# A change to a kernel

A Trainium2 kernel in raw Bass. Each change is traced through the code before it is run; then its result is given, and at the end why.

## The inputs

From the reference program:

~~~python
kernel_name = 'mk_seq_preln_d1_jaxref_r2_f092b4'
_drawn_inputs = setup_inputs
def setup_inputs(seed: int=0):
    np.random.seed(seed)
    _w = jnp.asarray
    def _L0_attn_setup():
        import jax, jax.numpy as jnp
        import numpy as np
        import math
        B, L, D, N = (8, 2048, 512, 16)
        key = jax.random.key(seed)
        k1, k2, k3, k4, k5, k6 = jax.random.split(key, 6)
        return {'x': jax.random.normal(k1, (B, L, D), dtype=jnp.float32), 'delta': jax.random.normal(k2, (D, N, 1), dtype=jnp.float32), 'alpha': jax.random.normal(k3, (D, N, 1), dtype=jnp.float32), 'beta': jax.random.normal(k4, (D, N, 1), dtype=jnp.float32), 'gamma': jax.random.normal(k5, (D, N), dtype=jnp.float32), 'omega': jax.random.normal(k6, (D,), dtype=jnp.float32)}
    _L0_attn_in = _L0_attn_setup()
    def _L0_ffn_setup():
        import jax, jax.numpy as jnp
        import numpy as np
        SL, BS, HS = (1024, 4, 512)
        FF = 2048
        E, RANK, TOPK = (8, 64, 2)
        key = jax.random.key(seed)
        ks = jax.random.split(key, 7)
        s = 0.02
        return {'x': jax.random.normal(ks[0], (SL, BS, HS), jnp.float32), 'expert_weights': jax.random.uniform(ks[1], (SL * BS, TOPK), jnp.float32), 'expert_indices': jax.random.randint(ks[2], (SL * BS, TOPK), 0, E).astype(jnp.int32), 'w1_A': jax.random.normal(ks[3], (E * RANK, HS), jnp.float32) * s, 'w1_B': jax.random.normal(ks[4], (E * RANK, FF), jnp.float32) * s, 'w2_A': jax.random.normal(ks[5], (E * RANK, FF), jnp.float32) * s, 'w2_B': jax.random.normal(ks[6], (E * RANK, HS), jnp.float32) * s}
    _L0_ffn_in = _L0_ffn_setup()
    _d = {'L0_attn_x': _L0_attn_in['x'], 'L0_attn_delta': _L0_attn_in['delta'], 'L0_attn_alpha': _L0_attn_in['alpha'], 'L0_attn_beta': _L0_attn_in['beta'], 'L0_attn_gamma': _L0_attn_in['gamma'], 'L0_attn_omega': _L0_attn_in['omega'], 'L0_ffn_expert_weights': _L0_ffn_in['expert_weights'], 'L0_ffn_expert_indices': _L0_ffn_in['expert_indices'], 'L0_ffn_w1_A': _L0_ffn_in['w1_A'], 'L0_ffn_w1_B': _L0_ffn_in['w1_B'], 'L0_ffn_w2_A': _L0_ffn_in['w2_A'], 'L0_ffn_w2_B': _L0_ffn_in['w2_B']}
    _x0 = _d['L0_attn_x']
    _d['L0_attn_x'] = jax.random.normal(jax.random.fold_in(jax.random.key(seed), 1), (8, 4096, 512), dtype=_x0.dtype)
    del _x0
    return _d
def setup_inputs(seed=0):
    import zlib
    import numpy as np
    out = dict(_drawn_inputs(seed))
    spreads = {}
    factors = {'L0_ffn_expert_weights': 8.0,
     'L0_ffn_w1_A': 8.0,
     'L0_ffn_w1_B': 8.0,
     'L0_ffn_w2_A': 8.0,
     'L0_ffn_w2_B': 8.0}
    for name, (base, spread) in spreads.items():
        noise = np.random.default_rng([zlib.crc32(name.encode()), seed]).standard_normal(out[name].shape)
        drawn = base * np.exp(spread * noise) if base else spread * noise
        out[name] = jnp.asarray(drawn.astype(out[name].dtype))
    for name, factor in factors.items():
        out[name] = (out[name] * factor).astype(out[name].dtype)
    return out
~~~

## The kernel

This version passes the check below. Parts that the changes do not touch are left out, as marked.

~~~python
from contextlib import ExitStack
import concourse.bass as bass
from concourse import mybir
F32 = mybir.dt.float32
I32 = mybir.dt.int32
ALU = mybir.AluOpType
ACT = mybir.ActivationFunctionType
AX_X = mybir.AxisListType.X
P = 128
FAR = 1e36
TINY = 1e-30
EPS = 1e-5
def wait(eng, sem, value):
    if isinstance(value, int) and value <= 0:
        return
    eng.wait_ge(sem, value)
def now(eng, *values):
    for v in values:
        if not isinstance(v, int):
            eng.compute_val(v)
def hold(eng, sem, value, met):
    now(eng, value)
    eng.wait_ge(met, 1)
    wait(eng, sem, value)
def build(nc, x, delta, alpha, beta, gamma, omega, ew, ei, w1a, w1b, w2a, w2b, out, ei_experts=8):
    B, L, D = x.shape
    N = gamma.shape[1]
    CH = L // P
    HB = P // CH
    NH = B // HB
    DG = D // P
    R = B * CH
    UC = P // N
    NU = D // UC
    UT = P // UC
    KD = 2 * UC
    NK = D // KD
    SB = KD // 2
    BT = UT // 2
    NT = NH * DG
    NB = NT * BT
    QB = UC // 2
    CR = 2 * P
# ... lines 44 to 49 stand in the diff
    PR = P // PIECES
    YP = CH // PR
    ZR = P // 4
    assert UC == 8 and NH == 2 and HB * NH == B and NL % LBUF == 0
    E = ei_experts
    RANK = w1a.shape[0] // E
    T = ei.shape[0]
    TK = ei.shape[1]
    FF = w1b.shape[1]
    ER = E * RANK
    KC = D // P
    FC = FF // P
# ... lines 62 to 70 left out
    assert T == L and PIECES % 4 == 0
    assert TK * TT == 2 * NK and TT * 4 == P
# ... lines 73 to 75 left out
    o_rows = out.rearrange("b (c s) d -> s (b c) d", s=P)
    o_tok = out.rearrange("b l d -> (b l) d")
    ctx = ExitStack()
    with ctx:
        def sb(name, shape, dt=F32):
            return ctx.enter_context(nc.sbuf_tensor(name, shape, dt))
        def sem(name):
            return ctx.enter_context(nc.semaphore(name))
        taps_d = nc.dram_tensor("taps_d", [NK, SB, P + ZR, 2], F32).ap()
        decay_d = nc.dram_tensor("decay_d", [NK, P, N, KD], F32).ap()
        y_d = nc.dram_tensor("y_d", [T + 1, D], F32).ap()
        slot_d = nc.dram_tensor("slot_d", [SL, 2], F32).ap()
# ... lines 88 to 94 stand in the diff
        far = sb("far", [P, CR + P])
        half = sb("half", [P, 2])
        carry = sb("carry", [P, 2, (UC + 1) * P])
        chunk_s = sb("chunk_s", [P, 2, P])
        shift_s = sb("shift_s", [P, 2, HB, CH])
        state = sb("state", [P, 2, P])
        mean = sb("mean", [P, R])
        var = sb("var", [P, R])
        rstd = sb("rstd", [P, R])
# ... lines 104 to 115 left out
        zero = xn_row[:, D + 2 * NQ * E:D + 2 * NQ * E + 4 * ZR].rearrange("p (a z) -> p a z", a=2)
        o = D + 2 * NQ * E + 4 * ZR
        slot_init = xn_row[0:NSC, o:o + 2 * P].rearrange("c (p w) -> c p w", w=2)
        assert o + 2 * P <= 2 * UC * P
        loadbuf = xb[:, 1].rearrange("p a b -> p (a b)")[:, D * N:].rearrange("p (k r d) -> p k r d", k=LBUF, r=LR)
        decays = xb[:, 1].rearrange("p a b -> p (a b)")[:, 0:D * N].rearrange("p (k n d) -> p k n d", k=NK, n=N)
# ... lines 122 to 135 left out
        wb_row = wb[:].rearrange("p h s m d -> p (h s m d)")
        w1at = wb_row[:, 0:KC * ER].rearrange("p (c r) -> p c r", c=KC)
        assert KC * ER == SB * 2 * P and FF == SB * 2 * P
        tok_x = wide[:].rearrange("p (k h d) -> p k h d", k=2, h=2)
        turned_taps = wide[0:SB // 2, :].rearrange("p (h k i d) -> p h k i d", h=TB, k=2, d=2)
        taps_in = wide[:].rearrange("p (s m) -> p s m", s=SB)
# ... lines 142 to 145 left out
        w1as = dk[:, 0, :].rearrange("p (c r) -> p c r", c=KC)
# ... lines 147 to 191 left out
        s_par = sem("s_par")
        s_om = sem("s_om")
        s_const = sem("s_const")
        s_prep = sem("s_prep")
        s_tap = sem("s_tap")
        s_own = sem("s_own")
        s_exp = sem("s_exp")
        s_cp = sem("s_cp")
# ... lines 200 to 206 stand in the diff
        s_free = sem("s_free")
        s_load2 = [sem(f"s_load2{k}") for k in range(LR2)]
        s_free2 = sem("s_free2")
# ... lines 210 to 216 stand in the diff
        s_low = sem("s_low")
        s_xn = sem("s_xn")
        s_loc = sem("s_loc")
        s_cs = sem("s_cs")
        s_tr = sem("s_tr")
        s_sh = sem("s_sh")
        s_ca = sem("s_ca")
# ... lines 224 to 231 stand in the diff
        s_idx = sem("s_idx")
        s_rt = sem("s_rt")
        s_rp = sem("s_rp")
        s_slot0 = sem("s_slot0")
        s_scat = [sem(f"s_scat{k}") for k in range(SQ)]
        s_sf = sem("s_sf")
        s_slots = sem("s_slots")
        s_wl = sem("s_wl")
# ... lines 240 to 271 left out
        def tile_half(g, i):
            return (i // BT + g) % 2
        xb_row = xb[:].rearrange("p h a b -> p (h a) b")
        def unit_view(eng, g, i, k):
            row = tile_half(g, i) * P
            col = (i % BT) * KD + k * UC
            if not isinstance(i, int):
                row, col = eng.snap(row), eng.snap(col)
            return xb_row[:, bass.ds(row, P), bass.ds(col, UC)]
        def over_tiles(eng, tile, after_rows=None):
# ... lines 282 to 284 left out
            with eng.Fori(2, TT // 2 + 1) as p:
# ... lines 286 to 289 left out
            with eng.Fori(TT // 2 + 1, (NQ - 1) // 2) as p:
# ... lines 291 to 296 left out
        def is_in(q, n):
            return not isinstance(q, int) or q < n
        def expert(eng, q):
            at = q if isinstance(q, int) else eng.snap(q)
            return eng.value_load(t_e[0:1, bass.ds(at, 1)], min_val=0, max_val=E - 1)
        def over_blocks(eng, g, step):
            step(g * NK, True, False)
            with eng.Fori(g * NK + 1, (g + 1) * NK - 1) as i:
                step(i, False, False)
            step((g + 1) * NK - 1, False, True)
        def over_tile_blocks(eng, g, step):
            for t in range(g * DG, (g + 1) * DG):
                step(t * BT, True, False)
                with eng.Fori(t * BT + 1, (t + 1) * BT - 1) as i:
                    step(i, False, False)
                step((t + 1) * BT - 1, False, True)
        def tiles_in(i, g):
            return ((i - g * BT) // BT) * 16 * PIECES
        @block.gpsimd
        def _(pool):
# ... lines 317 to 327 left out
            const(pool.affine_select(out=own[:], in_=own[:], compare_op=ALU.is_ge, fill=0.0,
                                     base=0, pattern=[[-N, UC]], channel_multiplier=1))
            const(pool.affine_select(out=own[:], in_=own[:], compare_op=ALU.is_ge, fill=0.0,
                                     base=N - 1, pattern=[[N, UC]], channel_multiplier=-1))
# ... lines 332 to 335 left out
            const(pool.memset(wb[:, 0, :, :, 0:2 * ZR], 0.0))
            const(pool.memset(near[:], 0.0))
# ... lines 338 to 366 left out
            def keep(n):
                pool.wait_ge(s_load[n % LBUF], 16 * (n // LBUF + 1))
                pool.tensor_copy(xb_row[:, n * LR:(n + 1) * LR, :], loadbuf[:, n % LBUF, :, 0:P]).then_inc(s_keep, 1)
            def send(c):
# ... lines 371 to 374 left out
                pool.indirect_dma_start(
                    out=slot_d, out_offset=bass.IndirectOffsetOnAxis(ap=pos_col[:, c:c + 1], axis=0),
                    in_=row_col[:, 2 * c:2 * c + 2], in_offset=None,
                    bounds_check=SL - 1, oob_is_err=False).then_inc(s_scat[c % SQ], 16)
            def clear(h):
                pool.memset(wb[:, h, :, :, 0:2 * ZR], 0.0).then_inc(s_wz, 1)
            for n in range(NL):
                keep(n)
# ... lines 383 to 395 stand in the diff
                for h in range(2):
                    wait(pool, s_s[2 * (1 - k) + h], 16 * ((q + 1) // 2))
                pool.tensor_copy(pick_s[:, 2 * k:2 * k + 2], slot_s[:, bass.ds(at, 2)]).then_inc(s_pk, 1)
                hold(pool, s_pk, q + 1, s_const)
                for h in range(2):
                    hold(pool, s_ys, 2 * q + h + 1, s_const)
                    pool.indirect_dma_start(
                        out=o_tok[0:T], out_offset=bass.IndirectOffsetOnAxis(ap=pick_s[:, 2 * k + h:2 * k + h + 1], axis=0),
                        in_=route_o[:, 1 - k, h, :], in_offset=None,
                        bounds_check=T - 1, oob_is_err=False, compute_op=ALU.add).then_inc(s_s[2 * k + h], 16)
            def tile_start(i, g):
                return isinstance(i, int) and i % BT == 0 and i != g * NK
            def centres(g):
                def centre(i, first, final):
                    for k in range(2):
                        u = 2 * i + k
                        if k == 0 and tile_start(i, g):
                            place_decays(i)
                        if not (g == 0 and isinstance(i, int) and i < BT):
                            wait(pool, s_x, tiles_in(i, g))
                        wait(pool, s_xn, u - 1)
                        wait(pool, s_st, u - 1)
                        pool.tensor_tensor(cen[:, k, 0:UC // 2].rearrange("p d r -> p r d"),
                                           unit_view(pool, g, i, k)[:, :, 0:UC // 2],
                                           mean[:, g * P:(g + 1) * P][:, :, None].to_broadcast([P, P, UC // 2]),
                                           ALU.subtract).then_inc(s_cen, 1)
                        if g == 1 and first and k == 0:
                            scatter(NQ - 1, 0)
                        if k == 0 and not tile_start(i, g) and not (g == 1 and first):
                            place_decays(i)
                        if g == 0 and first and k == 1:
# ... lines 427 to 437 stand in the diff
            def gather(q, k):
                at = q * 2 if isinstance(q, int) else pool.snap(q * 2)
                wait(pool, s_tt, 2 * (q - 1))
                for h in range(2):
                    wait(pool, s_g[2 * k + h], 16 * (q // 2))
                pool.tensor_copy(pick_g[:, 2 * k:2 * k + 2], slot_g[:, bass.ds(at, 2)]).then_inc(s_pg, 1)
                hold(pool, s_pg, q + 1, s_const)
                for h in range(2):
                    pool.indirect_dma_start(
                        out=tok_x[:, k, h, :], out_offset=None, in_=y_d,
                        in_offset=bass.IndirectOffsetOnAxis(ap=pick_g[:, 2 * k + h:2 * k + h + 1], axis=0),
                        bounds_check=T, oob_is_err=False).then_inc(s_g[2 * k + h], 16)
            def stage_up(q, e):
                col = pool.snap(e * RANK)
                wait(pool, s_a, q)
                pool.tensor_copy(w1as, w1at[:, :, bass.ds(col, RANK)]).then_inc(s_w1, 1)
            def stage_down(q, e, b):
                col = pool.snap(e * RANK)
                wait(pool, s_dn, 4 * (q - 1) + b + 1)
                dst = w2as.rearrange("p (h f) r -> p h f r", h=2)[:, :, 2 * b:2 * b + 2, :]
                src = w2at[:, :, bass.ds(col, RANK)].rearrange("p (h f) r -> p h f r", h=2)[:, :, 2 * b:2 * b + 2, :]
                pool.tensor_copy(dst, src).then_inc(s_w2, 1)
            def tile(q, k, first, rows):
# ... lines 461 to 467 left out
                    pool.wait_ge(s_w1, NQ)
                    clear(0)
                if not first:
                    if isinstance(q, int) and q == 1:
                        pool.wait_ge(s_copy, 64)
                        pool.wait_ge(s_outb, 16 * YP)
                    scatter(q - 1, 1 - k)
                if is_in(q, NQ - 1):
# ... lines 476 to 482 stand in the diff
            e = expert(pool, 0)
            pool.wait_ge(s_wc, FC)
            for b in range(4):
                stage_down(0, e, b)
            pool.wait_ge(s_wc, FC + KC)
            stage_up(0, e)
            over_tiles(pool, tile)
            pool.wait_ge(s_up, 4 * NQ)
            clear(1)
            place_decays(NK)
            pool.wait_ge(s_dn, 4 * NQ)
            pool.wait_ge(s_dv, 2 * DV_STATS)
            centres(1)
        @block.sync
        def _(sp):
            def piece(g, t, j, per=PR):
                v = ((t + g) % 2) * P + j * per, g * P + j * per, (t % DG) * P
                return [a if isinstance(a, int) else sp.snap(a) for a in v]
            def load_tile(g, t, pieces, stored=None, per=PR):
# ... lines 502 to 530 stand in the diff
            sp.dma_start(idx[:], ei.rearrange("(p j) k -> p j k", p=P)).then_inc(s_idx, 16)
            sp.dma_start(wgt[:], ew.rearrange("(p j) k -> p j k", p=P)).then_inc(s_idx, 16)
            for k in range(LBUF):
                sp.dma_start(loadbuf[:, k], x_rows[:, k * LR:(k + 1) * LR, :]).then_inc(s_load[k], 16)
            sp.wait_ge(s_const, 1)
            sp.dma_start(om[0:SB // 2], omega.rearrange("(u s d) -> s u d", d=2, s=SB // 2)).then_inc(s_om, 16)
            sp.wait_ge(s_const, NCONST)
            sp.dma_start(slot_d.rearrange("(c p) w -> c p w", p=P), slot_init).then_inc(s_slot0, 16)
            sp.dma_start(y_d[T:T + 1].rearrange("a (p z) -> (a p) z", z=4 * ZR),
                         zero[0:D // (4 * ZR)].rearrange("p a z -> p (a z)")).then_inc(s_yz, 16)
            sp.dma_start(taps_d.rearrange("k s i d -> (k s) i d")[:, P:P + ZR, :]
                         .rearrange("(a p) i d -> p a (i d)", p=P), zero).then_inc(s_tab, 16)
            with sp.Fori(1, NL // LBUF) as q:
                for k in range(LBUF):
                    at = sp.snap(q * (LBUF * LR) + k * LR)
                    read = (q - 1) * LBUF + k + 1
                    now(sp, read)
                    wait(sp, s_free, read)
                    wait(sp, s_keep, read)
# ... lines 550 to 572 stand in the diff
                    for j in range(2 * PIECES * paced // (BT - 1), 2 * PIECES * (paced + 1) // (BT - 1)):
                        if first and 0 <= j < PIECES:
                            load_tile(g, t + 1, [j])
                        elif not first and 0 <= j < PIECES:
                            store_tile(g, t - 1, [j])
                        elif PIECES <= j < 2 * PIECES and not first and not final:
# ... lines 579 to 586 stand in the diff
                            copy_out(j - 2)
            def copy_out(j):
                rows = slice(j * (T // 4), (j + 1) * (T // 4))
                sp.dma_start(o_tok[rows, 0:(DG - 1) * P], y_d[rows, 0:(DG - 1) * P]).then_inc(s_copy, 16)
            def tiles(g):
                t0 = g * DG
                tile(g, t0, True, False)
                with sp.Fori(t0 + 1, t0 + DG - 1) as t:
                    tile(g, t, False, False)
                tile(g, t0 + DG - 1, False, True)
            tiles(0)
            sp.wait_ge(s_xn, 2 * NK)
# ... lines 599 to 602 left out
            sp.wait_ge(s_ev, UT * DG)
            store_tile(0, DG - 1, range(YP))
            def up_load(q, k):
                row = sp.snap(expert(sp, q) * RANK)
                wait(sp, s_up, 4 * (q - 1))
                for h in range(2):
                    sp.dma_start(w1bs[h * RANK:(h + 1) * RANK, k, :],
                                 w1b[bass.ds(row, RANK), h * (FF // 2):(h + 1) * (FF // 2)]).then_inc(s_wu[k], 16)
            def store_last(j):
                r0, row, d0 = piece(0, DG - 1, j)
                sp.dma_start(o_rows[:, row:row + PR, d0:d0 + P], xb_row[:, r0:r0 + PR, :]).then_inc(s_outb, 16)
# ... lines 614 to 622 left out
            for j in range(YP):
                store_last(j)
            for j in (2, 3):
                copy_out(j)
            for j in range(YP, PIECES):
                up_load(2 + j - YP, j % 2)
                sp.wait_ge(s_outb, 16 * j)
                store_last(j)
            with sp.Fori((2 + PIECES - YP) // 2, (NQ - 1) // 2) as p:
                for k in range(2):
# ... lines 633 to 640 stand in the diff
            sp.wait_ge(s_ev, UT * NT)
            store_tile(1, NT - 1, range(PIECES))
            for k in range(2):
                for h in range(2):
# ... lines 645 to 651 stand in the diff
            act.activation(par[:, 4, :], par[:, 0, :], ACT.Sigmoid).then_inc(s_prep, 1)
            act.activation(par[:, 5, :], par[:, 1, :], ACT.Sigmoid).then_inc(s_prep, 1)
            act.wait_ge(s_prep, 4)
            act.activation(par[:, 7, :], par[:, 6, :], ACT.Ln).then_inc(s_prep, 1)
            act.wait_ge(s_prep, 11)
            def table(i):
                h = i % 2
                wait(act, s_tap, i - 1)
# ... lines 660 to 662 left out
            def table_copied(i):
# ... lines 664 to 666 left out
                act.activation(turned_taps[:, i % TB].rearrange("p k i d -> p k d i"),
                               ps[0:SB // 2, 4 * h, :].rearrange("p (k d i) -> p k d i", k=2, d=2), ACT.Copy)
                act.activation(decays[:, i].rearrange("p n d -> p d n"),
                               ps[:, 4 * h + 1, 0:2 * P].rearrange("p (d n) -> p d n", n=N), ACT.Copy).then_inc(s_cp, 1)
            def table_out(i):
                act.wait_ge(s_cp, i + 1)
                act.dma_start(decay_d[i].rearrange("s n d -> s (n d)"),
                              decays[:, i].rearrange("p n d -> p (n d)")).then_inc(s_dec, 16)
                act.dma_start(taps_d[i, :, 0:P, :].rearrange("(k s) i d -> s k (i d)", k=2),
                              turned_taps[:, i % TB].rearrange("p k i d -> p k (i d)")).then_inc(s_tapd[i % TB], 16)
            act.wait_ge(s_const, NCONST)
            for i in range(NK):
                table(i)
                if i > 0:
                    table_copied(i - 1)
                if i > 1:
                    table_out(i - 2)
            table_copied(NK - 1)
            table_out(NK - 2)
            table_out(NK - 1)
            act.wait_ge(s_tab, 16)
# ... lines 688 to 704 stand in the diff
                    if not isinstance(i, int):
                        col = act.snap(col)
                    wait(act, s_pe, QB * (u - 1))
                    if first and k == 1 and i == NK:
                        for j in range(2):
                            act.wait_ge(s_s[j], 16 * ((NQ + 1) // 2))
                    act.activation(carry[:, k, 0:CR + P], far[:], ACT.Exp, scale=rate[:, bass.ds(col, 1)])\
                       .then_inc(s_ca, 1)
                    wait(act, s_cs, u + 1)
                    wait(act, s_st, u - 1)
                    act.activation(shift_s[:, k, :, 1:CH],
                                   ps[:, QB * k, 2 * P:3 * P]
                                   .rearrange("p (b c) -> p b c", b=HB)[:, :, 0:CH - 1],
                                   ACT.Copy, scale=coef[:, bass.ds(col, 1)]).then_inc(s_sh, 1)
# ... lines 719 to 733 stand in the diff
            def lower(i, k, h):
                taps = wb[:, h, k * QB:(k + 1) * QB]
                wait(act, s_rev, 2 * i + k + 1)
                act.activation(taps[2 * ZR:P, :, :, 2 * ZR:P], taps[0:2 * ZR, :, :, 0:2 * ZR], ACT.Copy)\
                   .then_inc(s_low, 1)
            def reversed_first(g):
                if g == 1:
                    act.wait_ge(s_wz, 2)
# ... lines 742 to 759 stand in the diff
                    act.wait_ge(s_wt, n + 1)
                    act.activation(dst, ps[:, turn_bank(n), :], ACT.Copy).then_inc(s_wc, 1)
            weights_out(0, FC + KC)
            def turned(q):
                for h in range(2):
                    wait(act, s_tt, 2 * q + h + 1)
                    act.activation(tok_t[:, 2 * h:2 * h + 2, :].rearrange("p c t -> p (c t)"), ps[:, 6 + h, :],
                                   ACT.Copy)\
# ... lines 768 to 773 left out
            def load2(n, i, pair):
                at = P + n
                if not isinstance(n, int):
                    at = act.snap(at)
                if i % 2 == 0:
                    wait(act, s_free2, pair - 1)
                act.dma_start(ring2[:, i], x_rows[:, bass.ds(at, 1), :].rearrange("s r d -> s (r d)"))\
                   .then_inc(s_load2[i], 16)
            def tile(q, k, first, rows):
                for b in range(4):
# ... lines 784 to 791 left out
                    if b == 2 and is_in(q, NQ - 1):
                        turned(q + 1)
                if is_in(q, NQ - 2):
                    deviation(q + 2, k)
                    gelu_table()
            deviation(0, 0)
            turned(0)
            deviation(1, 1)
            gelu_table()
            over_tiles(act, tile, lambda: deviations(1))
# ... lines 802 to 808 stand in the diff
            def row_stats(q):
                for k in range(LBUF):
                    wait(dve, s_load[k], 16 * (q + 1))
                    for r in range(LR):
                        at = q * (LBUF * LR) + k * LR + r
                        if not isinstance(q, int):
                            at = dve.snap(at)
                        ins = dve.bn_stats(stats1[:, bass.ds(at, 1), :].rearrange("p a b -> p (a b)"),
                                           loadbuf[:, k, r, :])
                    ins.then_inc(s_free, 1)
            def row_stats_rest():
                with dve.Fori(2, NL // LBUF) as q:
                    row_stats(q)
                dve.wait_ge(s_free, NL)
            def row_stats2(n, i):
                at = n if isinstance(n, int) else dve.snap(n)
                wait(dve, s_load2[i], 16 * (n // LR2 + 1))
                dve.bn_stats(stats2[:, bass.ds(at, 1), :].rearrange("p a b -> p (a b)"), ring2[:, i, :])
            def keep2(q, i):
                at = P + (q - 1) * LR2 + i
                if not isinstance(q, int):
                    at = dve.snap(at)
                if isinstance(q, int):
                    dve.wait_ge(s_outb, 16 * YP)
                else:
                    dve.wait_ge(s_outb, 16 * ((q - 1) // 2 + 1))
                dve.tensor_copy(xb_row[:, bass.ds(at, 2), :],
# ... lines 836 to 864 left out
            dve.tensor_scalar(par[:, 3, :], par[:, 3, :], (1.0 / N) ** 0.5, None, ALU.mult).then_inc(s_prep, 1)
# ... lines 866 to 936 left out
            def centre(g, i, k):
                u = 2 * i + k
                if not (g == 0 and isinstance(i, int) and i < BT):
                    wait(dve, s_x, tiles_in(i, g))
                wait(dve, s_xn, u - 1)
                dve.tensor_tensor(cen[:, k, UC // 2:].rearrange("p d r -> p r d"),
                                  unit_view(dve, g, i, k)[:, :, UC // 2:],
                                  mean[:, g * P:(g + 1) * P][:, :, None].to_broadcast([P, P, UC // 2]),
                                  ALU.subtract).then_inc(s_cend, 1)
# ... lines 946 to 953 left out
            def add(g, i, k):
                u = 2 * i + k
                view = unit_view(dve, g, i, k)
                wait(dve, s_pe, QB * (u + 1))
                view = view.rearrange("p r (b d) -> p r b d", d=2)
                dve.tensor_tensor(view, view, ps[:, QB * k:QB * k + QB, 0:2 * P]
                                  .rearrange("p b (d r) -> p r b d", d=2), ALU.add).then_inc(s_ev, 1)
            def steps(g, i, begin, end):
                last = isinstance(i, int) and i == (g + 1) * NK - 1
                for k in range(2):
                    u = 2 * i + k
                    if not (end and k == 1):
                        stage(g, i if k == 0 else i + 1, 1 - k)
                    if not end:
                        centre(g, i + 1, k)
                    wait(dve, s_sh, u + 1)
                    wait(dve, s_ca, u + 1)
                    wait(dve, s_pe, QB * (u - 1))
                    dve.tensor_tensor_scan(state[:, k, :], carry[:, k, CR:CR + P],
                                           shift_s[:, k].rearrange("p b c -> p (b c)"), 0.0,
                                           ALU.mult, ALU.add).then_inc(s_st, 1)
                    if not (begin and k == 0):
                        add(g, i if k == 1 else i - 1, 1 - k)
                if end:
                    add(g, i, 1)
                    if not last:
                        centre(g, i + 1, 0)
                        stage(g, i + 1, 0)
                        centre(g, i + 1, 1)
            dve.wait_ge(s_keep, NL)
            centre(0, 0, 0)
            stage(0, 0, 0)
            centre(0, 0, 1)
            over_tile_blocks(dve, 0, lambda i, begin, end: steps(0, i, begin, end))
# ... lines 988 to 1016 left out
            def weigh(q, k, h):
                col = 2 * q + h
                col = col if isinstance(col, int) else dve.snap(col)
                wait(dve, s_s[2 * k + h], 16 * (q // 2))
                wait(dve, s_wo, 2 * (q + 1))
                dve.tensor_scalar(route_o[:, 1 - k, h, :], ps[:, 6 + h, :], slot_w[:, bass.ds(col, 1)], None, ALU.mult)\
                   .then_inc(s_ys, 1)
            def stage_out(q):
                col = dve.snap(expert(dve, q) * D)
                wait(dve, s_wo, 2 * q)
                dve.tensor_copy(w2bs, w2bd[:, bass.ds(col, D)]).then_inc(s_w3, 1)
            def tile(q, k, first, rows):
                if not first:
# ... lines 1030 to 1033 left out
                if not first:
# ... lines 1035 to 1039 left out
                if first:
# ... lines 1041 to 1062 left out
            centre(1, NK, 0)
            for h in range(2):
                weigh(NQ - 1, 0, h)
            stage(1, NK, 0)
            centre(1, NK, 1)
            over_tile_blocks(dve, 1, lambda i, begin, end: steps(1, i, begin, end))
        @block.tensor
        def _(pe):
# ... lines 1071 to 1078 left out
            def table(i):
                h = i % 2
                wait(pe, s_cp, i - 1)
                o = ps[0:SB // 2, 4 * h, :].rearrange("p (k d i) -> p k d i", k=2, d=2)
# ... lines 1083 to 1088 left out
                pe.matmul(o[:, :, :, P - 1], ident[:, 0:SB // 2], om[:, 2 * i:2 * i + 2, :],
# ... lines 1090 to 1094 left out
            for i in range(NK):
                table(i)
            pe.wait_ge(s_cp, NK)
            def chunk(i, k, h):
# ... lines 1099 to 1103 left out
                for d in range(2):
                    for b in range(QB):
                        ins = pe.matmul(ps[b * 2 * N:(b + 1) * 2 * N, QB * k, 2 * P:3 * P],
                                        near[:, h, k * QB + b, d:d + 2, :].rearrange("p z n -> p (z n)"),
# ... lines 1108 to 1110 left out
            def local(i, k, h):
                wait(pe, s_low, 2 * i + k + 1)
                for b in (1, 2, 3, 0):
                    if b == 0:
                        wait(pe, s_sh, 2 * i + k + 1)
                    for d in range(2):
                        ins = pe.matmul(ps[:, QB * k + b, d * P:(d + 1) * P], wb[:, h, k * QB + b, d, :],
# ... lines 1118 to 1120 left out
            def between(i, k):
                u = 2 * i + k
                wait(pe, s_st, u + 1)
                for d in range(2):
                    for b in range(QB):
                        rows = slice(b * 2 * N, (b + 1) * 2 * N)
                        ins = pe.matmul(ps[:, QB * k + b, d * P:(d + 1) * P], carry[rows, k, d * P:(d + 1) * P],
# ... lines 1128 to 1130 left out
            def steps(i, h, begin=False):
                for k in range(2):
                    if isinstance(i, int) and i == NK and k == 1:
                        pe.wait_ge(s_ys, 2 * NQ)
                    chunk(i, k, h)
                    if not (begin and k == 0):
                        between(i if k == 1 else i - 1, 1 - k)
                    local(i, k, h)
            def over_halves(g):
                for t in range(g * DG, (g + 1) * DG):
                    steps(t * BT, 0, True)
                    with pe.Fori(t * BT // 2, (t + 1) * BT // 2 - 1) as p:
                        steps(p * 2 + 1, 1)
                        steps(p * 2 + 2, 0)
                    steps((t + 1) * BT - 1, 1)
                    between((t + 1) * BT - 1, 1)
            over_halves(0)
            def turn_weights(n0, n1):
                for n in range(n0, n1):
                    wait(pe, s_wc, n - 3)
                    for m in range(KC):
                        src = load2a[:, m, n * P:(n + 1) * P] if n < FC \
                            else load1a[:, m, (n - FC) * P:(n - FC + 1) * P]
                        ins = pe.transpose(ps[:, turn_bank(n), m * P:(m + 1) * P], src, ident[:])
                    ins.then_inc(s_wt, 1)
            pe.wait_ge(s_ev, UT * DG - 1)
            pe.wait_ge(s_wl, 16 * KC)
            turn_weights(0, FC)
            pe.wait_ge(s_ev, UT * DG)
# ... lines 1160 to 1218 left out
            def tile(q, k, first, rows):
                up(q, k, 0)
                up(q, k, 1)
                if not first:
# ... lines 1223 to 1257 left out
~~~

## The check

Each version is built for the chip and then run in the instruction-level simulator with its race detector on. The run must end, and the outputs must be finite and agree with the reference within bounds. A version can fail by a data race, a semaphore race, a deadlock, NaN or inf, wrong values, a read of memory that it has not written, or a refusal by the build. The simulator fills memory that was never written with NaN and refuses most reads of bytes that still belong to an earlier tile.

## Change 1, to the kernel above

~~~diff
--- before.py
+++ after.py
@@ -44,6 +44,7 @@
     LR = 4
     LBUF = 4
     TB = 4
+    WB = 4
     NL = P // LR
     LR2 = 4
     PIECES = 16
@@ -88,7 +89,7 @@
         xb = sb("xb", [P, 2, P, P])
         wb = sb("wb", [P, 2, SB, 2, P])
         near = sb("near", [P, 2, SB, 3, N])
-        dk = sb("dk", [P, 2, N * KD])
+        dk = sb("dk", [P, WB, N * KD])
         wide = sb("wide", [P, 2 * UC * P])
         cen = sb("cen", [P, 2, UC, P])
         xn = sb("xn", [P, 2, UC, P])
@@ -200,7 +201,7 @@
         s_tab = sem("s_tab")
         s_dec = sem("s_dec")
         s_tapd = [sem(f"s_tapd{k}") for k in range(TB)]
-        s_dk = sem("s_dk")
+        s_dk = [sem(f"s_dk{k}") for k in range(WB)]
         s_wd = sem("s_wd")
         s_keep = sem("s_keep")
         s_load = [sem(f"s_load{k}") for k in range(LBUF)]
@@ -210,7 +211,7 @@
         s_dv = sem("s_dv")
         s_std = sem("s_std")
         s_x = sem("s_x")
-        s_w = [sem(f"s_wk{k}") for k in range(2)]
+        s_w = [sem(f"s_wk{k}") for k in range(WB)]
         s_cen = sem("s_cen")
         s_cend = sem("s_cend")
         s_rev = sem("s_rev")
@@ -224,8 +225,7 @@
         s_st = sem("s_st")
         s_pe = sem("s_pe")
         s_ev = sem("s_ev")
-        s_out = sem("s_out")
-        s_first = sem("s_first")
+        s_put = [sem(f"s_put{k}") for k in range(PIECES)]
         s_wl1 = sem("s_wl1")
         s_outb = sem("s_outb")
         s_copy = sem("s_copy")
@@ -383,13 +383,10 @@
                 if NL // 2 <= n < NL // 2 + SENT:
                     send(n - NL // 2)
             def place_decays(i):
-                h = i % 2
-                if not isinstance(i, int):
-                    h = pool.snap(h)
-                dst = near[:, bass.ds(h, 1)].rearrange("p h s z n -> p (h s) z n")[:, :, 0:3:2, :]
-                src = dk[:, bass.ds(h, 1)].rearrange("p h (n s d) -> p (h s) d n", s=SB, d=2)
+                dst = near[:, i % 2][:, :, 0:3:2, :]
+                src = dk[:, i % WB].rearrange("p (n s d) -> p s d n", s=SB, d=2)
                 wait(pool, s_loc, 2 * (i - 1))
-                wait(pool, s_dk, 16 * (i + 1))
+                wait(pool, s_dk[i % WB], 16 * (i // WB + 1))
                 pool.tensor_copy(dst, src).then_inc(s_wd, 1)
             def scatter(q, k):
                 at = q * 2 if isinstance(q, int) else pool.snap(q * 2)
@@ -427,11 +424,8 @@
                             clear(1)
                         if g == 0 and SENT + u < NSEND:
                             send(SENT + u)
-                if g == 0:
-                    for i in range(NK):
-                        centre(i, i == 0, i == NK - 1)
-                else:
-                    over_tile_blocks(pool, g, lambda i, begin, end: centre(i, isinstance(i, int) and i == NK, end))
+                for i in range(g * NK, (g + 1) * NK):
+                    centre(i, i == g * NK, i == (g + 1) * NK - 1)
             pool.wait_ge(s_keep, NL)
             pool.wait_ge(s_dv, DV_STATS - 1)
             centres(0)
@@ -476,7 +470,8 @@
                     for b in range(1, 4):
                         stage_down(q + 1, e, b)
             pool.wait_ge(s_sf, 4)
-            pool.wait_ge(s_first, 16 * YP * DG)
+            for j in range(YP):
+                pool.wait_ge(s_put[j], 16 * DG)
             pool.wait_ge(s_yz, 16)
             gather(0, 0)
             gather(1, 1)
@@ -502,29 +497,20 @@
                 for j in pieces:
                     r0, row, d0 = piece(g, t, j, per)
                     if stored is not None:
-                        y_done, o_done = stored(j)
-                        wait(sp, s_first, y_done)
-                        wait(sp, s_out, o_done)
+                        wait(sp, s_put[j], 16 * stored(j))
                     sp.dma_start(xb_row[:, bass.ds(r0, per), :], x_rows[:, bass.ds(row, per), bass.ds(d0, P)])\
                       .then_inc(s_x, 16)
             y_rows = y_d[0:T].rearrange("(c s) d -> s c d", s=P)
             def stored(g, t):
-                def until(j):
-                    if g == 1:
-                        return 0, 16 * (PIECES - YP) * (DG - 1) + 16 * PIECES * (t - DG) + 16 * (j + 1)
-                    if j < YP:
-                        return 16 * YP * t + 16 * (j + 1), 0
-                    return 0, 16 * (PIECES - YP) * t + 16 * (j + 1 - YP)
-                return until
+                return lambda j: t + 1 if g == 0 or j < YP else t
             def store_tile(g, t, pieces):
                 for j in pieces:
                     r0, row, d0 = piece(g, t, j)
                     if g == 0 and j < YP:
-                        sp.dma_start(y_rows[:, j * PR:(j + 1) * PR, bass.ds(d0, P)],
-                                     xb_row[:, bass.ds(r0, PR), :]).then_inc(s_first, 16)
+                        dst = y_rows[:, j * PR:(j + 1) * PR, bass.ds(d0, P)]
                     else:
-                        sp.dma_start(o_rows[:, bass.ds(row, PR), bass.ds(d0, P)],
-                                     xb_row[:, bass.ds(r0, PR), :]).then_inc(s_out, 16)
+                        dst = o_rows[:, bass.ds(row, PR), bass.ds(d0, P)]
+                    sp.dma_start(dst, xb_row[:, bass.ds(r0, PR), :]).then_inc(s_put[j], 16)
             for j, a in enumerate((delta, alpha, beta)):
                 sp.dma_start(par[:, j, :], a.rearrange("(u d) n o -> u (d n o)", d=UC)).then_inc(s_par, 16)
             sp.dma_start(par[:, 3, :], gamma.rearrange("(u d) n -> u (d n)", d=UC)).then_inc(s_par, 16)
@@ -550,23 +536,21 @@
                     sp.dma_start(loadbuf[:, k], x_rows[:, bass.ds(at, LR), :])\
                         .then_inc(s_load[k], 16)
             sp.wait_ge(s_keep, NL)
-            def load_weights(i, h):
+            def load_weights(i, k):
                 kb = i % NK if isinstance(i, int) else sp.snap(i % NK)
                 row = taps_d[bass.ds(kb, 1)].rearrange("k s i d -> k (s i d)")
                 dec = decay_d[bass.ds(kb, 1)].rearrange("k s n d -> (k s) (n d)")
-                turned, placed = 2 * (i - 1), i - 1
-                kept = 16 * i
-                now(sp, turned, placed, kept)
+                turned, placed = 2 * (i - WB + 1), i - WB + 1
+                now(sp, turned, placed)
                 wait(sp, s_rev, turned)
                 src = bass.AP(row.tensor, row.offset, [[2, ZR], [2 * (P + ZR), SB], [1, 2 * P]])
-                sp.dma_start(taps_in[h * ZR:(h + 1) * ZR], src).then_inc(s_w[h], 16)
+                sp.dma_start(taps_in[k * ZR:(k + 1) * ZR], src).then_inc(s_w[k], 16)
                 wait(sp, s_wd, placed)
-                wait(sp, s_dk, kept)
-                sp.dma_start(dk[:, h, :], dec).then_inc(s_dk, 16)
+                sp.dma_start(dk[:, k, :], dec).then_inc(s_dk[k], 16)
             def tile(g, t, first, final):
                 for b in range(BT):
-                    if not (first and b == 0) and not (final and b == BT - 1):
-                        load_weights(t * BT + b + 1, (b + 1) % 2)
+                    if not (first and b == 0) and not (final and b + WB > BT):
+                        load_weights(t * BT + b + WB - 1, (b + WB - 1) % WB)
                     if b == 0 and not first:
                         wait(sp, s_ev, UT * t)
                     paced = b - 1 if first else b
@@ -579,8 +563,8 @@
                             load_tile(g, t + 1, [j - PIECES], stored(g, t - 1))
                     if final and g == 0 and b >= BT // 2:
                         if b == BT // 2:
-                            sp.wait_ge(s_out, 16 * (PIECES - YP) * t)
-                            sp.wait_ge(s_first, 16 * YP * t)
+                            for j in range(PIECES):
+                                sp.wait_ge(s_put[j], 16 * t)
                         j = b - BT // 2
                         sp.dma_start(load2a[:, j, :], w2a[j * P:(j + 1) * P, :]).then_inc(s_wl, 16)
                         if j >= 2:
@@ -633,8 +617,8 @@
                     up_load(p * 2 + k, k)
             up_load(NQ - 1, 0)
             sp.wait_ge(s_a, NQ)
-            load_weights(NK, 0)
-            load_weights(NK + 1, 1)
+            for k in range(WB):
+                load_weights(NK + k, k)
             sp.wait_ge(s_dv, 2 * DV_STATS)
             sp.wait_ge(s_wo, 2 * NQ)
             tiles(1)
@@ -645,7 +629,8 @@
                     sp.wait_ge(s_s[2 * k + h], 16 * ((NQ + 1 - k) // 2))
             sp.wait_ge(s_copy, 64)
             sp.wait_ge(s_outb, 16 * PIECES)
-            sp.wait_ge(s_out, 16 * (PIECES - YP) * (DG - 1) + 16 * PIECES * DG)
+            for j in range(PIECES):
+                sp.wait_ge(s_put[j], 16 * (NT if j < YP else NT - 1))
         @block.scalar
         def _(act):
             act.wait_ge(s_par, 64)
@@ -688,17 +673,17 @@
             for k in range(TB):
                 act.wait_ge(s_tapd[k], 16 * (NK // TB))
             act.wait_ge(s_dec, 16 * NK)
-            for h in range(2):
-                row = taps_d[h:h + 1].rearrange("k s i d -> k (s i d)")
+            for k in range(WB):
+                row = taps_d[k:k + 1].rearrange("k s i d -> k (s i d)")
                 src = bass.AP(row.tensor, row.offset, [[2, ZR], [2 * (P + ZR), SB], [1, 2 * P]])
-                wait(act, s_dk, 16 * h)
-                act.dma_start(taps_in[h * ZR:(h + 1) * ZR], src).then_inc(s_w[h], 16)
-                act.dma_start(dk[:, h, :], decay_d[h:h + 1].rearrange("k s n d -> (k s) (n d)")).then_inc(s_dk, 16)
+                act.dma_start(taps_in[k * ZR:(k + 1) * ZR], src).then_inc(s_w[k], 16)
+                act.dma_start(dk[:, k, :], decay_d[k:k + 1].rearrange("k s n d -> (k s) (n d)")).then_inc(s_dk[k], 16)
             def deviations(g):
                 act.wait_ge(s_dv, (g + 1) * DV_STATS - 1)
                 act.activation(rstd[:, g * P:(g + 1) * P], var[:, g * P:(g + 1) * P], ACT.Sqrt,
                                bias=eps[:, 0:1]).then_inc(s_std, 1)
-            def steps(i, h, first, final):
+            def steps(i, m, first, final):
+                h = m % 2
                 for k in range(2):
                     u = 2 * i + k
                     col = 2 * (i % NK) + k
@@ -719,15 +704,15 @@
                     if first and k == 0:
                         act.wait_ge(s_wz, 1 if i == 0 else 3)
                     if not final:
-                        reverse(i + 1, k, 1 - h)
+                        reverse(i + 1, k, (m + 1) % WB)
                     if k == 0:
                         lower(i, 1, h)
                     elif not final:
                         lower(i + 1, 0, 1 - h)
-            def reverse(i, k, h):
-                dst = wb[:, h, k * QB:(k + 1) * QB]
-                src = taps_in[h * ZR:(h + 1) * ZR, k * QB:(k + 1) * QB].rearrange("p s (m d) -> p s d m", d=2)[:, :, :, ::-1]
-                wait(act, s_w[h], 16 * (i // 2 + 1))
+            def reverse(i, k, m):
+                dst = wb[:, m % 2, k * QB:(k + 1) * QB]
+                src = taps_in[m * ZR:(m + 1) * ZR, k * QB:(k + 1) * QB].rearrange("p s (m d) -> p s d m", d=2)[:, :, :, ::-1]
+                wait(act, s_w[m], 16 * (i // WB + 1))
                 wait(act, s_loc, 2 * (i - 1))
                 act.activation(dst[0:ZR], src, ACT.Copy)
                 act.activation(dst[ZR:2 * ZR, :, :, ZR:P], src[:, :, :, 0:P - ZR], ACT.Copy).then_inc(s_rev, 1)
@@ -742,18 +727,19 @@
                 for k in range(2):
                     reverse(g * NK, k, 0)
                 lower(g * NK, 0, 0)
-            def over_parities(g):
+            def over_quarters(g):
                 steps(g * NK, 0, True, False)
-                with act.Fori(g * NK // 2, (g + 1) * NK // 2 - 1) as p:
-                    steps(p * 2 + 1, 1, False, False)
-                    steps(p * 2 + 2, 0, False, False)
-                steps((g + 1) * NK - 1, 1, False, True)
+                with act.Fori(g * NK // WB, (g + 1) * NK // WB - 1) as p:
+                    for m in range(1, WB + 1):
+                        steps(p * WB + m, m % WB, False, False)
+                for m in range(1, WB):
+                    steps((g + 1) * NK - WB + m, m, False, m == WB - 1)
             reversed_first(0)
             act.activation(spare[:, 1:2], eps[:], ACT.Sqrt)
             deviations(0)
             act.activation(spare[:, 2:3], eps[:], ACT.Exp)
             act.wait_ge(s_rt, NROUTE)
-            over_parities(0)
+            over_quarters(0)
             def weights_out(n0, n1):
                 for n in range(n0, n1):
                     dst = w2at[:, n, :] if n < FC else w1at[:, n - FC, :]
@@ -802,7 +788,7 @@
             reversed_first(1)
             for h in range(2):
                 act.wait_ge(s_s[2 + h], 16 * (NQ // 2))
-            over_parities(1)
+            over_quarters(1)
         @block.vector
         def _(dve):
             stats1 = wb_row[:, KC * ER:KC * ER + 6 * P].rearrange("p (r f) -> p r f", f=6)
~~~

### Trace

1. Hunks in order.
 - `WB = 4` is added.
 - `dk` grows from `[P, 2, N*KD]` to `[P, WB, N*KD]`.
 - `s_dk` becomes four semaphores, and `s_w` goes from two to four.
 - `s_out` and `s_first` become `s_put[0..15]`, one per piece.
 - `place_decays` takes slot `i % WB` of `dk` and half `i % 2` of `near`.
 - `centres` is fully unrolled for both g.
 - Pool's wait before `gather` moves to `s_put[0..3]`.
 - `load_tile`, `stored` and `store_tile` use `s_put[j]`.
 - `load_weights` loads WB-1 blocks ahead; its `s_dk` wait goes.
 - The wait before `load2a` becomes 16 waits.
 - Four weight loads precede g=1, and four start on the scalar queue.
 - The final waits move to `s_put`.
 - `reverse` takes slot `m`, and `over_parities` becomes `over_quarters`.

2. Sizes: P=128, D=512, L=4096, so N=16, CH=32, HB=4, NH=2, DG=4, UC=8, KD=16, NK=32, SB=8, BT=8, QB=4, NT=8, ZR=32, and with PIECES=16: PR=8, YP=4.

3. Is there room for the taps and decays? `taps_in = wide[:].rearrange("p (s m) -> p s m", s=SB)` is [128, 8, 256]. Slots 0..3 at `k*ZR` cover partitions 0..127, in bounds. `dk` adds 2*256*4 = 2048 bytes per partition. The remaining allocations are partly left out, so no total can be formed; the growth is small. Semaphores grow by 3+2+14 = 19; the Trainium skill's overview gives 256 per core, and the printed list is far below that.

4. Which blocks get loaded? The scalar queue loads 0..3. In tile 0, b=0 is skipped; b=1 loads 0+1+3=4 into slot (1+3)%4=0, and b=7 loads 10 into slot 2. Tile 1, b=0 loads 11 into slot 3. Tile 3 stops when `b + WB > BT`, so b=4 is last: 24+4+3=31, slot 3. For g=1, sp loads 32..35, tile 4 b=1 loads 36 (`kb` = 4), and tile 7 b=4 loads 63. Every block is loaded once, in slot i%4.

5. May a slot be overwritten early? Loading i overwrites block i-4 in `taps_in`. `turned = 2 * (i - WB + 1)` asks for 2(i-3) on `s_rev`, which is both halves of blocks 0..i-4. For i=4 that is 2, for i=20 it is 34, for i=63 it is 120. For `dk`, `placed = i - 3` counts places 0..i-4. Both match exactly. `s_rev` comes on the second activation of each half, which scalar runs after the first in its strict FIFO; the old code relied on that increment in the same place, and the slot number does not alter it.

6. Can increments on one `s_dk[k]` or `s_w[k]` overlap now that `kept` is gone? The DMA page warns against two in-flight DMAs sharing a semaphore. `placed` follows pool's wait of `16 * (i // WB + 1)` on that very slot, so the previous `dk` DMA has fully arrived before the next issues. `turned` follows scalar's wait on `s_w[m]` likewise. At i=32, slot 0 has had blocks 0,4,..,28 (eight) plus block 32, and both waits ask 16*9. No other DMA counts there.

7. Does the scalar loop feed `reverse` the right slot? `steps(0,0)` reverses block 1 from slot 1. In the Fori, p=0..6: m=1 gives i=4p+1, reversing 4p+2 from slot 2; m=3 reverses 4p+4 from slot 0; m=4 passes `m % WB`=0 with i=4p+4, h=0, reversing 4p+5 from slot 1. The loop ends at 28. The tail does 29, 30, 31, with `final` only at m=3. For g=1, p=8..14 gives 33..60, then 61..63. `h = m % 2` equals i%2, which agrees with PE's `steps(p * 2 + 1, 1)`. Inputs start at partition 0, 32, 64 or 96 with 32 lanes and go to lanes 0 or 32 of `wb`; these are quadrant starts, and each innermost pattern is as before.

8. Could the changed look-ahead deadlock? sp at (t,b) loads 8t+b+3 and waits for reverse and place of block 8t+b-1. Before, it loaded 8t+b+1 and waited 2*(8t+b) on `s_rev`: the same point. The paced tile loads and stores therefore stand behind the same progress. Before g=1, block 35 needs `s_rev` 64 and `s_wd` 32; g=0 produces both, since 32 blocks are reversed twice and placed once. `place_decays(NK)` then waits only on block 32's own load.

9. Does unrolling pool's g=1 alter its order? `tile_start(i, g)` holds at i=40, 48, 56, which were ints under `over_tile_blocks` too. `first` is i=32 in both, so `scatter(NQ - 1, 0)` runs once and block 32 is placed once, by `place_decays(NK)`. `tiles_in(32,1)` = 3*256, unchanged. The `near`/`dk` operands are [128, 8, 2, 16], as before.

10. Are the store counts right? For g=0, piece j of tile t is the (t+1)th increment; `stored` returns t+1. In tile 1 the load of tile 2 waits `s_put[j]` 16. Pieces j≥YP of tile 3 go through `s_outb` instead, so in g=1 tile 4 is their fourth store: `stored` gives t=4. For j<YP it is the fifth: t+1=5. Tile 5: 6 and 5. The end asks 128 and 112; totals are 8 and 7 stores. A load and the store it waits for have the same rows `r0`, so per-piece ordering suffices.

11. Do the store waits arrive where needed? Tile 3's stores of tile 2 run j=0..15 by b=3 (range(13,18)), so at b=4 the 16 waits for 48 can be met, and all earlier tiles have left the half before `load2a` and `copy_out`. Pool waits 64 on `s_put[0..3]`, met by `store_tile(0, DG - 1, range(YP))`, before reading `y_d`. In g=1, no wait on `s_put[j]` stands between the tile 6 and tile 7 stores, but the only later wait is the full total, which no partial mix meets.

12. Are partitions 64..127 of `wide` free? At the start only `turned_taps` in partitions 0..3 is printed, and the `s_tapd` waits cover it. `tok_x` is first written by `gather`, after the last g=0 stores and so after the last reverse; it is last used before `s_a` NQ, which sp awaits ahead of the four loads. `w1as` lies in `dk[:, 0, :]`, with the same guard. Aliases in lines left out are not visible.

13. Weighing: counts, slots and waits agree at both ends and at the g=0/g=1 seam. The riskiest new access is the load of block i into a `taps_in` or `dk` slot without `kept`; `wait(sp, s_rev, turned)` and `wait(sp, s_wd, placed)` close it. Residual doubt is unseen space and aliases. The forecast is a pass.

Verdict before the run: it passes the check (chance of passing: 86 in 100).

### Result

The version passed the check. It also gave the right result on a Trainium2 chip.

## Why change 1 passed

A near version failed with a semaphore race:

~~~text
SemaphoreRace: SP (I-11384) waits for semaphore $151 s_first >= 16, which can be met by SP (I-2109) (incremented it to 16) and also by SP (I-2148) (incremented it to 64): on hardware the wait may pass after either.
~~~

From that version to this one (the hunks that bear on the fault; 2 others are left out):

~~~diff
--- before.py
+++ after.py
@@ -226,6 +226,5 @@
         s_pe = sem("s_pe")
         s_ev = sem("s_ev")
-        s_out = sem("s_out")
-        s_first = sem("s_first")
+        s_put = [sem(f"s_put{k}") for k in range(PIECES)]
         s_wl1 = sem("s_wl1")
         s_outb = sem("s_outb")
@@ -498,27 +498,18 @@
                     r0, row, d0 = piece(g, t, j, per)
                     if stored is not None:
-                        y_done, o_done = stored(j)
-                        wait(sp, s_first, y_done)
-                        wait(sp, s_out, o_done)
+                        wait(sp, s_put[j], 16 * stored(j))
                     sp.dma_start(xb_row[:, bass.ds(r0, per), :], x_rows[:, bass.ds(row, per), bass.ds(d0, P)])\
                       .then_inc(s_x, 16)
             y_rows = y_d[0:T].rearrange("(c s) d -> s c d", s=P)
             def stored(g, t):
-                def until(j):
-                    if g == 1:
-                        return 0, 16 * (PIECES - YP) * (DG - 1) + 16 * PIECES * (t - DG) + 16 * (j + 1)
-                    if j < YP:
-                        return 16 * YP * t + 16 * (j + 1), 0
-                    return 0, 16 * (PIECES - YP) * t + 16 * (j + 1 - YP)
-                return until
+                return lambda j: t + 1 if g == 0 or j < YP else t
             def store_tile(g, t, pieces):
                 for j in pieces:
                     r0, row, d0 = piece(g, t, j)
                     if g == 0 and j < YP:
-                        sp.dma_start(y_rows[:, j * PR:(j + 1) * PR, bass.ds(d0, P)],
-                                     xb_row[:, bass.ds(r0, PR), :]).then_inc(s_first, 16)
+                        dst = y_rows[:, j * PR:(j + 1) * PR, bass.ds(d0, P)]
                     else:
-                        sp.dma_start(o_rows[:, bass.ds(row, PR), bass.ds(d0, P)],
-                                     xb_row[:, bass.ds(r0, PR), :]).then_inc(s_out, 16)
+                        dst = o_rows[:, bass.ds(row, PR), bass.ds(d0, P)]
+                    sp.dma_start(dst, xb_row[:, bass.ds(r0, PR), :]).then_inc(s_put[j], 16)
             for j, a in enumerate((delta, alpha, beta)):
                 sp.dma_start(par[:, j, :], a.rearrange("(u d) n o -> u (d n o)", d=UC)).then_inc(s_par, 16)
@@ -573,6 +564,6 @@
                     if final and g == 0 and b >= BT // 2:
                         if b == BT // 2:
-                            sp.wait_ge(s_out, 16 * (PIECES - YP) * t)
-                            sp.wait_ge(s_first, 16 * YP * t)
+                            for j in range(PIECES):
+                                sp.wait_ge(s_put[j], 16 * t)
                         j = b - BT // 2
                         sp.dma_start(load2a[:, j, :], w2a[j * P:(j + 1) * P, :]).then_inc(s_wl, 16)
~~~

The look-ahead for the weights is where it could most easily have broken. The old `load_weights` at block b of tile t loaded block 8t+b+1. At b=3 of tile 1 it waited for 11 placements, so block 10's `dk` transfer, issued at b=1 after the four `s_first` stores of b=0, had arrived. Its `kept` wait reached block 11 too. This is likely what let the shared counts pass.

With `WB` the same point loads block 14 and also waits for 11 placements. But block 10 was now issued at b=7 of tile 0, before any store. Nothing waited on then follows the four stores that raise `s_first` to 64, so `s_first >= 16` could be met by the first or the fourth. The message names this: incremented to 16, or to 64.

The line that keeps this version right is `wait(sp, s_put[j], 16 * stored(j))`, with `.then_inc(s_put[j], 16)` on each store. Through tile 6, piece j's next store is issued only after a wait for the previous one: that of a load, the full waits in the final tile of g=0, or Pool's wait for 64 on pieces 0..3. No `s_put[j]` wait stands between the stores of tiles 6 and 7, but only the full total is waited for after them. The rule comes from the message. The Trainium skill's DMA page gives the ground: transfers in flight on one semaphore can fill each other's count.

The trace in hindsight. The forecast was right. Steps 10 and 11 decided it: per-piece counts 16, 80 or 64 at tile 4, and totals 128 and 112 recount correctly. They close the fault of the near version, though the trace did not say that the longer look-ahead makes the old shared counts unsafe. Step 8's "the same progress" holds for blocks reversed and placed, but not for transfers: the dropped `kept` wait had also held SP until block 8t+b's `dk` transfer had arrived.

Step 12 is false in "after the last g=0 stores": of those stores, `gather` waits only for the ones on `s_put[j]`, at 64 for j = 0..3, and `store_last` later issues all 16 pieces of tile 3 on `s_outb`. Its conclusion stands, since the stores that it waits for follow `s_ev` at `UT * DG`, after the last reverse.

Steps 3 and 12 rested on left-out lines for space and aliases, as did step 11 for `load2a`. The pass settles space and aliases for the simulator, and the chip run gave the right result.

To carry over. When weights are fetched further ahead and a wait is dropped, check which other counts on that DMA queue relied on the old waits. Give stores that are in flight together their own semaphores when a wait asks for one of them.
